# A change to a kernel

A Trainium2 kernel in raw Bass for eight cores. Each change is traced through the code before it is run; then its result is given, and at the end why.

## The inputs

From the reference program:

~~~python
kernel_name = 'mk_prb_d1_jaxref_1024_9348d3'
~~~

The reference program's inputs, by name, type and shape, before any split over the cores:

~~~text
L0_attn_h_t: float32 [8, 2048, 1024]
L0_attn_W_DQ: float32 [1024, 32]
L0_attn_b_DQ: float32 [32]
L0_attn_W_UQ: float32 [32, 1024]
L0_attn_b_UQ: float32 [1024]
L0_attn_W_DKV: float32 [1024, 32]
L0_attn_b_DKV: float32 [32]
L0_attn_W_UK: float32 [32, 1024]
L0_attn_b_UK: float32 [1024]
L0_attn_W_UV: float32 [32, 1024]
L0_attn_b_UV: float32 [1024]
L0_attn_W_QR: float32 [32, 256]
L0_attn_b_QR: float32 [256]
L0_attn_W_KR: float32 [1024, 32]
L0_attn_b_KR: float32 [32]
L0_attn_W_O: float32 [1024, 1024]
L0_attn_b_O: float32 [1024]
L0_ffn_router_w: float32 [8, 1024]
L0_ffn_router_b: float32 [8]
L0_ffn_temperature: float32 [1]
L0_ffn_wg: float32 [8, 1024, 2048]
L0_ffn_wp: float32 [8, 1024, 2048]
L0_ffn_wo: float32 [8, 2048, 1024]
~~~

## The kernel

This version passes the check below. Parts that the changes do not touch are left out, as marked.

~~~python
import math
import contextlib
import numpy as np
import ml_dtypes
import concourse.bass as bass
import concourse.mybir as mybir
F32 = mybir.dt.float32
BF16 = mybir.dt.bfloat16
F16 = mybir.dt.float16
I32 = mybir.dt.int32
AF = mybir.ActivationFunctionType
ALU = mybir.AluOpType
AX = mybir.AxisListType
D = 1024
DC = 32
DHR = 32
H = 8
DK = 128
E = 8
FF = 2048
EPS = 1e-5
SC = 1.0 / math.sqrt(DK + DHR)
CAP = 544
TC = 512
REG = 2048
ZMAX = 1e25
NW = 12
KB, KR, KT, KE, KV, KP, KI, KO, KD, KW = 0, 1, 9, 10, 34, 50, 51, 179, 307, 339
KF = KW + 768
BF = ml_dtypes.bfloat16
XSLOTS = 16
SEM_NAMES = (["qc", "qk", "qwo", "qc2", "xw", "sc", "as"]
             + ["x%d" % i for i in range(XSLOTS)]
             + ["ys%d" % i for i in range(8)] + ["xs%d" % i for i in range(5)] + ["al%d" % i for i in range(4)] + ["yg%d" % i for i in range(5)]
             + ["w%d" % i for i in range(NW)]
             + ["t_pre", "t_tr", "t_pj", "t_tm", "t_q", "t_s", "t_pv", "t_uz", "t_gt", "t_wp",
                "t_x", "t_r", "t_hr", "s_rr", "v_rr", "v_hr", "t_g", "t_p", "t_o", "t_wf", "t_y",
                "v_pre", "v_st", "v_nm", "v_tr", "v_tm", "v_q", "v_uz", "v_rz", "v_un", "v_g", "v_t",
                "v_h", "v_x", "v_ea", "v_y", "v_pc", "v_zf", "v_wc", "v_ob", "v_ls", "p_mv", "p_wm", "v_tk", "s_tr", "v_fl", "v_fl2", "t_zf",
                "s_sd", "s_xn", "p_xn", "s_q", "s_pj", "s_ex", "s_g", "s_relu", "s_uz", "v_er", "v_yb", "t_cb", "v_wl", "s_rs", "p_r"]
             + ["r_z", "r_x", "r_xn", "r_sc", "r_sl", "r_xs", "r_w", "r_wo", "r_tx", "r_vx", "r_tg", "r_tp", "r_sr", "r_vh",
                "r_to", "r_so", "r_st", "r_tq", "r_vq", "r_ts", "r_vm", "r_se", "r_te", "r_ve", "r_tu", "r_vz",
                "r_vu", "r_tn", "r_vn", "r_ty", "r_g", "r_pr", "r_vc", "r_vy", "r_y"])
GPOS = {-1: [("T1", 0)], 1: [("B1", 0)], 2: [("C", 0), ("PJ", 2)], 5: [("C", 1), ("PJ", 3)], 8: [("C", 2)], 15: [("RK", 0)], 22: [("LS", 0)]}
GSLOT = {("T1", 0): (0,), ("B1", 0): (0,), ("C", 0): (0,)}
def gate_steps(n):
    return GPOS.get(n, [])
V_TILES = [8, 10, 12, 13, 14, 15]
P_TILES = [3, 6, 9, 12, 14]
TOK_BANK = (3, 4, 3, 3)
def normed(i):
    np_ = len([x for x in P_TILES if x <= i])
    return np_, i + 1 - np_
def copied(i):
    nv = len([x for x in V_TILES if x <= i])
    return nv, i + 1 - nv
UNIT_OF = {_e: _e + 1 for _e in range(7)}
K1 = 1
QPOS = 12
XFRONT = {15: (0, 1), 16: (2, 3, 4)}
LWFT = 5
JORD = (0, 4, 1, 2, 3)
XAT = ((0,), (1,), (2, 3), (4,), ())
GFT = ((1, 2, 3, 4, 5), (10, 11, 12, 13, 14))
YB = {3: 0, 4: 1, 5: 2, 7: 3}
WE = 2
WFT = (9, 10, 11)
CFT = 12
YFT = (5, 6)
def key_tiles(e):
    if e not in UNIT_OF:
        return []
    return list(range(K1 if e == 0 else 0, 16))
def next_unit(e):
    return UNIT_OF.get(e + 1)
def projected(e, ft):
    if e not in YB or ft not in YFT:
        return []
    i = 4 * YB[e] + 2 * YFT.index(ft)
    return [i, i + 1]
def plan():
    where, before, last, order = {}, {}, {}, [0, 1, 2, 3]
    def use(u, allowed):
        k = [x for x in order if x in allowed][0]
        order.remove(k)
        order.append(k)
        where[u], before[u], last[k] = k, last.get(k), u
    use(("Q", 0), (2,))
    use(("S", 0), (2,))
    for g in gate_steps(-1):
        use(g, GSLOT[g])
    for n in range(16 + K1):
        if n % 16 == 0:
            use(("U", n // 16), (3,))
        for n2 in (2 * n, 2 * n + 1):
            if n2 >= 1:
                use(("S", n2), (0, 1, 2))
            for g in gate_steps(n2):
                use(g, GSLOT.get(g, (0, 1, 2)))
        if n == QPOS:
            use(("Q", 1), (0, 1, 2))
        for j in XFRONT.get(n, ()):
            use(("X", 0, j), (0, 1, 2))
    for e in range(E):
        u = UNIT_OF.get(e)
        kts = key_tiles(e)
        if u is not None and e >= 1:
            use(("U", u), (3,))
        for ft in range(16):
            g, p = ("G", e, ft), ("P", e, ft)
            use(p, (0, 1, 2))
            where[g], before[g] = where[p], before[p]
            if before[p] is not None and before[p][0] == "P":
                before[g] = ("G",) + before[p][1:]
            if ft < len(kts):
                for p in range(2):
                    use(("S", 32 * u + 2 * kts[ft] + p), (0, 1, 2))
            if ft % 8 == 7:
                use(("R", e, ft // 8), (0, 1, 2))
            if e == WE and ft in WFT:
                use(("W", WFT.index(ft)), (0, 1, 2))
            if e == WE and ft == CFT:
                use(("CB", 0), (0, 1, 2))
            if e == 0 and ft == LWFT:
                use(("LW", 0), (0, 1, 2))
            for i in projected(e, ft):
                use(("Y", i), (0, 1, 2))
        for q in range(5):
            use(("O", e, q), [k for k in (0, 1, 2) if q != 1 or k != where[("O", e, 0)]])
            if q == 0:
                use(("H", e), (0, 1, 2))
            if q == 2 and next_unit(e) is not None:
                use(("Q", next_unit(e)), (0, 1, 2))
            if e + 1 < E:
                for j in XAT[q]:
                    use(("X", e + 1, j), [k for k in ((0, 1, 2, 3) if q >= 2 else (0, 1, 2)) if k != where[("O", e, q)]])
    return where, before
def freed(use):
    k, i = use[0], use[1]
    if k == "Q":
        return ("v_q", i) if i >= 1 else ("s_q", 1)
    if k == "S":
        return "s_ex", i + 1
    if k == "U":
        return ("v_uz", 2 * i) if i >= 1 else ("s_uz", 2)
    if k == "T1":
        return "v_g", 6
    if k == "B1":
        return "v_g", 8
    if k == "C":
        return "v_g", 11 + 6 * i
    if k == "PJ":
        return "s_pj", 2 * i + 2
    if k == "RK":
        return "v_t", 20
    if k == "LS":
        return "v_ls", 3
    if k == "LW":
        return "v_wl", 1
    if k == "W":
        return "v_pre", (7, 8, 10)[i]
    if k == "CB":
        return "v_pre", 11
    if k == "Y":
        return "v_y", i + 1
    if k == "X":
        return "v_x", 5 * i + use[2] + 1
    if k == "R":
        return "v_rr", 2 * i + use[2] + 1
    if k == "H":
        return "v_hr", i + 1
    if k == "G":
        return "s_relu", 16 * i + use[2] + 1
    if k == "P":
        return "v_h", 16 * i + use[2] + 1
    if JORD[use[2]] == 4:
        return "v_er", 2 * i + 1
    return "v_ea", 5 * i + use[2] + 1
def build_nc(T):
    NT = T // 128
    NB = T // 512
    WHERE, BEFORE = plan()
    nc = bass.Bass("TRN2", target_bir_lowering=False)
    dx = nc.dram_tensor("x", [T, D], F32, kind="ExternalInput").ap()
    dy = nc.dram_tensor("y", [T, D], F32, kind="ExternalOutput").ap()
    dw = {}
    for nm, shp in [("wo_attn", [H * DK, D]), ("wg", [E, D, FF]), ("wp", [E, D, FF]), ("wexp", [E, FF, D]),
                    ("pw", [33, 4 * D]), ("pq", [33, H * DHR]), ("bo", [D]), ("pk", [128, KF])]:
        dw[nm] = nc.dram_tensor(nm, shp, F32, kind="ExternalInput").ap()
    dw["pb"] = nc.dram_tensor("pb", [128, 512], BF16, kind="ExternalInput").ap()
    dxn = nc.dram_tensor("xn_rows", [T, D // 2], I32, kind="Internal").ap()
    dxs2 = nc.dram_tensor("xs_all", [E * REG, D], BF16, kind="Internal").ap()
    dor2 = nc.dram_tensor("out_all", [E * REG, D], F32, kind="Internal").ap()
    with contextlib.ExitStack() as stack:
        en = stack.enter_context
        S = {}
        for nm, shp, dt in [
            ("cb", [128, 512], BF16), ("cf", [128, KW], F32), ("tok", [128, NT, 1], F32), ("io", [128, 5], F16), ("rb16", [128, 2 * NT], F16),
            ("wcat", [128, 8, 104], BF16),
# ... lines 200 to 213 left out
        ]:
            S[nm] = en(nc.sbuf_tensor("s_" + nm, shp, dt)).ap()
        pb = en(nc.psum_tensor("psum8", [128, 4096], F32)).ap()
        pbf = pb.bitcast(BF16)
        m = {s: en(nc.semaphore("sem_" + s)) for s in SEM_NAMES}
# ... lines 219 to 237 left out
        WO = S["yg"].rearrange("p a b -> p (a b)").bitcast(BF16).rearrange("p (c d) -> p c d", d=D)
# ... lines 239 to 273 left out
        def bank(b, w=512):
            return pb[:, b * 512: b * 512 + w]
        def bankb(b, w=1024):
            return pbf[:, b * 1024: b * 1024 + w]
        def slot(k):
            return pb[:, k * 1024:(k + 1) * 1024]
        @block.sync
        def _(q):
            def load_x(i):
                q.dma_start(out=xin[:, i % XSLOTS, :], in_=dx[i * 128:(i + 1) * 128, :]).then_inc(m["x%d" % (i % XSLOTS)], 16)
# ... lines 284 to 291 left out
            def store_y(i):
                q.wait_ge(m["p_r"], i + 1)
                q.dma_start(out=dy[i * 128:(i + 1) * 128, :], in_=xin[:, i, :]).then_inc(m["ys%d" % (i // 2)], 16)
            def store_xn(i):
                np_, ns = normed(i)
                if i in P_TILES:
                    q.wait_ge(m["p_xn"], np_)
                else:
                    q.wait_ge(m["s_xn"], ns)
                q.dma_start(out=dxn[i * 128:(i + 1) * 128, :], in_=xn[:, i, :].bitcast(I32)).then_inc(m["xw"], 16)
# ... lines 302 to 410 left out
            def rows_of_y(i):
                np_, ns = normed(i)
                if i in P_TILES:
                    g.wait_ge(m["p_xn"], np_)
                else:
                    g.wait_ge(m["s_xn"], ns)
                g.tensor_scalar(xin[:, i, :], xin[:, i, :], S["rsd"][:, i, 1:2], S["nmr"][:, i:i + 1],
                                ALU.mult, ALU.add).then_inc(m["p_r"], 1)
# ... lines 419 to 515 left out
        def _(t):
            def keep_busy(n, b):
                for _ in range(n):
                    t.matmul(bank(b), warm[:, 0:128], warm[:, 128:640], start=True, stop=True)
# ... lines 520 to 534 left out
            def prep_g():
                t.wait_ge(m["v_pre"], 5)
                for h in range(H):
                    mm = t.matmul(pb[64:97, 4 * 512 + h * 34:4 * 512 + h * 34 + 33], wuqT[:, h, 0:33],
                                  wukT[:, h, 0:33], start=True, stop=True)
                mm.then_inc(m["t_pre"], 1)
            def copied_tile(j):
                nv, ns = copied(j)
                if j in V_TILES:
                    t.wait_ge(m["v_tr"], nv)
                else:
                    t.wait_ge(m["s_tr"], ns)
            def token_major(j):
                B = j // 4
# ... lines 549 to 601 left out
            def take_q0():
                t.wait_ge(m["v_tm"], 4)
                q_proj(0)
            def scores(u, kt, p):
                n2 = 2 * (16 * u + kt) + p
                k = take(("S", n2))
                if kt == 0 and p == 0:
                    if u == 0:
                        t.wait_ge(m["s_q"], 1)
                    else:
                        t.wait_ge(m["v_q"], u)
                if u == 0 and kt % 4 == 0 and p == 0:
                    t.wait_ge(m["s_pj"], 2 * (kt // 4) + 2)
                for c in range(4):
                    o = kt * 128 + 32 * c
                    t.matmul(bank(2 * k)[32 * c:32 * c + 32, :], S["P96"][0:64, o:o + 32], S["qt"][0:64, u % 2, p, :],
                             start=True, stop=True)
                    mm = t.matmul(bank(2 * k + 1)[32 * c:32 * c + 32, :], S["kk2"][64:128, o:o + 32],
                                  S["qt"][64:128, u % 2, p, :], start=True, stop=True)
                mm.then_inc(m["t_s"], 1)
# ... lines 622 to 653 left out
            token_major(NT - 1)
            def values(u, kt):
                n = 16 * u + kt
                t.wait_ge(m["s_ex"], 2 * n + 2)
                if kt == 0:
                    take(("U", u))
                    if u == 0:
                        t.wait_ge(m["v_tm"], 2 * NB)
                for b, w in ((6, S["ckt"][:, kt, :]), (7, S["onesb"][:, 0:32])):
                    for j in range(4):
                        mm = t.matmul(pb[32 * j:32 * j + 32, b * 512:(b + 1) * 512], w,
                                      S["Eb"][:, (2 * n + j // 2) % 4, (j % 2) * 512:(j % 2 + 1) * 512],
                                      start=(kt == 0), stop=(kt == 15))
                mm.then_inc(m["t_pv"], 1)
            def out_proj(i):
                k = take(("Y", i))
                t.wait_ge(m["v_un"], 2 * (i // 4) + 2)
                for dh in range(2):
                    for gg in range(2):
                        mm = t.matmul(bank(2 * k + dh), S["un"][:, gg, i * 128:(i + 1) * 128],
                                      S["wpr"][:, gg, dh * 512:(dh + 1) * 512], start=(gg == 0), stop=(gg == 1))
                mm.then_inc(m["t_y"], 1)
            def bias_everywhere():
                k = take(("CB", 0))
                t.wait_ge(m["v_pre"], 10)
                for dh in range(2):
                    mm = t.matmul(bank(2 * k + dh), S["onesb"][32 * dh:32 * dh + 1, :], S["c0"][32 * dh:32 * dh + 1, :],
                                  start=True, stop=True)
                mm.then_inc(m["t_cb"], 1)
            def bias_rows(b, sem):
                for dh in range(2):
                    mm = t.matmul(bank(b + dh), S["onesb"][32 * dh:32 * dh + 1, :], S["c0"][32 * dh:32 * dh + 1, :],
                                  start=False, stop=True)
                mm.then_inc(m[sem], 1)
            def out_weights(i):
# ... lines 689 to 700 left out
                mm.then_inc(m["t_wp"], 1)
            def gating(n2):
                for nm, it in gate_steps(n2):
                    if nm == "T1":
                        k = take((nm, it))
# ... lines 706 to 717 left out
                        t.wait_ge(m["v_g"], 10 + 6 * it)
                        t.matmul(pb[:, k * 1024:k * 1024 + 8], S["onesf"], cs[:, 2, :],
                                 start=True, stop=True).then_inc(m["t_gt"], 1)
                    if nm == "PJ":
                        project(it, 2 * take((nm, it)))
                    if nm == "RK":
                        k = take((nm, it))
                        t.wait_ge(m["v_t"], 15)
                        o = k * 1024
                        t.matmul(pb[:, o:o + 128], S["ltri"], S["selb"], start=True, stop=False)
                        for sh in range(1, NT):
                            t.matmul(pb[:, o + 8 * sh:o + 128], S["onesb"], S["selb"][:, 0:128 - 8 * sh],
                                     start=False, stop=(sh == NT - 1))
                        t.wait_ge(m["v_t"], 17)
                        t.matmul(pb[:, o + 512:o + 520], S["onesb"], S["cnt"], start=True, stop=True
                                 ).then_inc(m["t_gt"], 1)
                    if nm == "LS":
                        k = take((nm, it))
                        for j in range(2 * NT):
                            if j == 0:
                                t.wait_ge(m["v_ob"], 2)
                            if j == NT:
                                t.wait_ge(m["v_ob"], 3)
                            mm = t.matmul(pb[:, k * 1024:k * 1024 + 40], obh[:, :, j], obv[:, j, :],
                                          start=(j == 0), stop=(j == 2 * NT - 1))
                        mm.then_inc(m["t_gt"], 1)
            def weight_lists():
                k = take(("LW", 0))
                t.wait_ge(m["v_pc"], 12)
                for j in range(2 * NT):
                    mm = t.matmul(pb[:, k * 1024:k * 1024 + 120], obh[:, :, j], obw[:, j, :],
                                  start=(j == 0), stop=(j == 2 * NT - 1))
                mm.then_inc(m["t_gt"], 1)
            def x_tile(e, j):
                k = take(("X", e, j))
                t.wait_ge(m["xs%d" % j], 16 * (e + 1))
                r = 128 if j < 4 else 32
                for c in range(8):
                    mm = t.transpose(bankb(2 * k)[:, c * 128:c * 128 + r], xsb[0:r, j, c:D:8], S["eyeb"][0:r, 0:r])
                mm.then_inc(m["t_x"], 1)
            gating(-1)
            for n in range(16 + K1):
                for p in range(2):
                    if n or p:
                        scores(n // 16, n % 16, p)
                    gating(2 * n + p)
                if n == QPOS:
                    q_proj(1)
                for j in XFRONT.get(n, ()):
                    x_tile(0, j)
                if n > 0:
                    values((n - 1) // 16, (n - 1) % 16)
            values(1, K1 - 1)
            def up(e, ft, i, nm, sem):
                k = take((nm, e, ft))
                for c in range(8):
                    wi = 4 * (ft // 8) + 2 * i + c // 4
                    if ft % 8 == 0 and c % 4 == 0:
                        t.wait_ge(m["w%d" % wi], 16 * (e + 1))
                    wt = ring[:, wi, :].rearrange("p (c f) -> p c f", c=4)
                    mm = t.matmul(bank(2 * k + i), wt[:, c % 4, (ft % 8) * 128:(ft % 8 + 1) * 128], S["xT"][:, c, 0:TC],
                                  start=(c == 0), stop=(c == 7))
                mm.then_inc(m[sem], 1)
            def up_rest(e, hf):
                k = take(("R", e, hf))
                for c in range(8):
                    for g4 in range(4):
                        wt = ring[:, 4 * hf + 2 * (g4 // 2) + c // 4, :].rearrange("p (c f) -> p c f", c=4)
                        mm = t.matmul(pb[32 * g4:32 * g4 + 32, 2 * k * 512:(2 * k + 1) * 512], S["xT"][:, c, TC:CAP],
                                      wt[:, c % 4, (g4 % 2) * 512:(g4 % 2 + 1) * 512], start=(c == 0), stop=(c == 7))
                mm.then_inc(m["t_r"], 1)
            def hidden_rest(e):
                k = take(("H", e))
                t.wait_ge(m["v_rr"], 2 * e + 2)
                for b in range(4):
                    mm = t.transpose(bankb(2 * k)[:, b * 128:(b + 1) * 128], S["hr"][:, b * 128:(b + 1) * 128], S["eyeb"])
                mm.then_inc(m["t_hr"], 1)
            def down(e, q):
                k = take(("O", e, q))
                j = JORD[q]
                for f in range(16):
                    if q == 0:
                        if f % 4 == 0:
                            t.wait_ge(m["w%d" % (8 + f // 4)], 16 * (e + 1))
                        t.wait_ge(m["v_h"], 16 * e + f + 1)
                        if f == 8:
                            hidden_rest(e)
                    wt = ring[:, 8 + f // 4, :].rearrange("p (f d) -> p f d", f=4)
                    for dh in range(2):
                        mm = t.matmul(pb[:, (2 * k + dh) * 512:(2 * k + dh + 1) * 512],
                                      hT[:, f, j * 128:(j + 1) * 128], wt[:, f % 4, dh * 512:(dh + 1) * 512],
                                      start=(f == 0), stop=(f == 15))
                    if q == 4 and f % 4 == 3 and f < 15:
                        mm.then_inc(m["t_wf"], 1)
                mm.then_inc(m["t_o"], 1)
            def down_last(e, q):
                k = take(("O", e, q))
                j = JORD[q]
                for dh in range(2):
                    for f in range(16):
                        wt = ring[:, 8 + f // 4, :].rearrange("p (f d) -> p f d", f=4)
                        mm = t.matmul(pb[:, (2 * k + dh) * 512:(2 * k + dh + 1) * 512],
                                      hT[:, f, j * 128:(j + 1) * 128], wt[:, f % 4, dh * 512:(dh + 1) * 512],
                                      start=(f == 0), stop=(f == 15))
                    mm.then_inc(m["t_o"], 1)
            def down_rest(e, q):
                k = take(("O", e, q))
                t.wait_ge(m["v_hr"], e + 1)
                for f4 in range(4):
                    wt = ring[:, 8 + f4, :].rearrange("p (f d) -> p f d", f=4)
                    for dh in range(2):
                        for g4 in range(4):
                            mm = t.matmul(pb[32 * g4:32 * g4 + 32, (2 * k + dh) * 512:(2 * k + dh + 1) * 512],
                                          hT[:, 4 * f4 + g4, 512:544], wt[:, g4, dh * 512:(dh + 1) * 512],
                                          start=(f4 == 0), stop=(f4 == 3))
                mm.then_inc(m["t_o"], 1)
            def range_flag():
                t.wait_ge(m["v_zf"], 3)
                t.wait_ge(m["v_uz"], 14)
                t.matmul(bank(6)[0:1, 0:1], cs[:, 0, 3:4], S["onesf"][:, 0:1], start=True, stop=True).then_inc(m["t_zf"], 1)
            for e in range(E):
                u = UNIT_OF.get(e)
                kts = key_tiles(e)
                t.wait_ge(m["v_x"], 5 * (e + 1))
                for ft in range(16):
                    up(e, ft, 0, "G", "t_g")
                    up(e, ft, 1, "P", "t_p")
                    if ft < len(kts):
                        scores(u, kts[ft], 0)
                        scores(u, kts[ft], 1)
                    if 0 < ft <= len(kts):
                        values(u, kts[ft - 1])
                    if ft % 8 == 7:
                        up_rest(e, ft // 8)
                    if ft == 15 and len(kts) == 16:
                        values(u, 15)
                    if e == WE and ft in WFT:
                        out_weights(WFT.index(ft))
                    if e == WE and ft == CFT:
                        bias_everywhere()
                    if e == 0 and ft == LWFT:
                        weight_lists()
                    for i in projected(e, ft):
                        out_proj(i)
                for q in range(5):
                    if JORD[q] == 4:
                        down_rest(e, q)
                    elif 5 * e + q == 5 * E - 1:
                        down_last(e, q)
                    else:
                        down(e, q)
                    if q == 2 and next_unit(e) is not None:
                        q_proj(next_unit(e))
                    if e + 1 < E:
                        for j in XAT[q]:
                            x_tile(e + 1, j)
                    elif q == 0:
                        range_flag()
            t.wait_ge(m["v_fl"], 1)
            bad = t.value_load(S["fl"][0:1, 1:2])
            with t.If(bad > 0):
                for b in range(E * 4):
                    t.wait_ge(m["r_xs"], 16 * (b + 1))
                    if b >= 1:
                        t.wait_ge(m["r_so"], 4 * b)
                    for j in range(4):
                        for c in range(8):
                            mm = t.transpose(bankb(j)[:, c * 128:(c + 1) * 128], rxs[:, j, c:D:8], S["eyeb"])
                    mm.then_inc(m["r_tx"], 1)
                    t.wait_ge(m["r_vx"], b + 1)
                    for ft in range(16):
                        n = 16 * b + ft
                        if n >= 1:
                            t.wait_ge(m["r_vh"], n)
                        if ft % 4 == 0:
                            t.wait_ge(m["r_w"], 16 * (8 * b + 2 * (ft // 4) + 2))
                        for i, sem in ((0, "r_tg"), (1, "r_tp")):
                            wt = rwc[:, i, :].rearrange("p (c f) -> p c f", c=8)
                            for c in range(8):
                                mm = t.matmul(bank(i), wt[:, c, (ft % 4) * 128:(ft % 4 + 1) * 128], S["xT"][:, c, 0:512],
                                              start=(c == 0), stop=(c == 7))
                            mm.then_inc(m[sem], 1)
                    t.wait_ge(m["r_vh"], 16 * (b + 1))
                    t.wait_ge(m["r_wo"], 16 * 4 * (b + 1))
                    for j in range(4):
                        n = 4 * b + j
                        if n >= 1:
                            t.wait_ge(m["r_so"], n)
                        for f in range(16):
                            wt = rwc[:, 2 + f // 4, :].rearrange("p (f d) -> p f d", f=4)
                            for dh in range(2):
                                mm = t.matmul(bank(2 + dh), hT[:, f, j * 128:(j + 1) * 128],
                                              wt[:, f % 4, dh * 512:(dh + 1) * 512], start=(f == 0), stop=(f == 15))
                        mm.then_inc(m["r_to"], 1)
                for i in range(NT):
                    for h in range(H):
                        n = H * i + h
                        if n >= 1:
                            t.wait_ge(m["r_vu"], n)
                        if n == 0:
                            t.wait_ge(m["r_so"], 16 * E)
                        qs = S["P96"][64:97, i * 128:(i + 1) * 128]
                        t.matmul(pb[0:64, 4 * 512:4 * 512 + 128], S["Gt"][64:97, h, :], qs, start=True, stop=True)
                        t.matmul(pb[0:1, 5 * 512:5 * 512 + 128], S["gcst"][64:97, h:h + 1], qs, start=True, stop=True
                                 ).then_inc(m["r_tq"], 1)
                        t.wait_ge(m["r_vq"], 2 * n + 2)
                        for k in range(4):
                            t.matmul(bank(k), rqs[0:64, :], S["P96"][0:64, k * 512:(k + 1) * 512], start=True, stop=False)
                            mm = t.matmul(bank(k), rcs[0:1, :], rrl[0:1, :], start=False, stop=True)
                        mm.then_inc(m["r_ts"], 1)
                        t.wait_ge(m["r_se"], n + 1)
                        for k in range(NT):
                            mm = t.transpose(bankb(4 + k // 8)[:, (k % 8) * 128:(k % 8 + 1) * 128],
                                             rE[:, k * 128:(k + 1) * 128], S["eyeb"])
                        mm.then_inc(m["r_te"], 1)
                        t.wait_ge(m["r_ve"], n + 1)
                        for k in range(NT):
                            mm = t.matmul(bank(6, 32), rET[:, k, :], S["ckt"][:, k, :], start=(k == 0), stop=(k == NT - 1))
                        mm.then_inc(m["r_tu"], 1)
                    t.wait_ge(m["r_vu"], H * (i + 1))
                    for gg in range(2):
                        mm = t.transpose(bankb(7)[:, gg * 128:(gg + 1) * 128], run[:, gg * 128:(gg + 1) * 128], S["eyeb"])
                    mm.then_inc(m["r_tn"], 1)
                    t.wait_ge(m["r_vn"], i + 1)
                    for dh in range(2):
                        for gg in range(2):
                            t.matmul(bank(4 + dh), S["un"][:, gg, i * 128:(i + 1) * 128],
                                     S["wpr"][:, gg, dh * 512:(dh + 1) * 512], start=(gg == 0), stop=False)
                    bias_rows(4, "r_ty")
                    t.wait_ge(m["r_vy"], i + 1)
        @block.vector
        def _(v):
            v.memset(S["epsc"], EPS).then_inc(m["v_pre"], 1)
            v.memset(S["P96"][96:97, :], 1.0).then_inc(m["v_pre"], 1)
            def joint_weights():
                v.wait_ge(m["qc2"], 2 * 16)
                for k in range(3):
                    v.tensor_copy(S["wcat"][:, :, 8 + 32 * k:40 + 32 * k], wst[:, k, :].rearrange("p (c w) -> p c w", c=8)
                                  ).then_inc(m["v_wc"], 1)
            def prep_evac():
                v.wait_ge(m["t_pre"], 2)
                v.tensor_copy(S["wcat"][:, :, 0:8], bankb(4)[:, 0:64].rearrange("p (c e) -> p c e", c=8)
                              ).then_inc(m["v_pre"], 1)
                v.tensor_copy(wuqT[:, :, 0:33], bankb(4)[:, 64:336].rearrange("p (h c) -> p h c", h=8)[:, :, 0:33]
                              ).then_inc(m["v_pre"], 1)
                v.wait_ge(m["t_pre"], 3)
                v.tensor_copy(wukT[:, :, 0:33], bankb(5)[:, 0:272].rearrange("p (h c) -> p h c", h=8)[:, :, 0:33])
                v.tensor_copy(wuvT[:, :, 0:33], bankb(5)[:, 272:544].rearrange("p (h c) -> p h c", h=8)[:, :, 0:33]
                              ).then_inc(m["v_pre"], 1)
            def prep_g():
                v.wait_ge(m["t_pre"], 4)
                gps = pb[64:97, 4 * 512:4 * 512 + 272].rearrange("p (h c) -> p h c", h=8)
                v.tensor_copy(S["Gt"][64:97, :, 0:32], gps[:, :, 0:32])
                v.tensor_copy(S["gcst"][64:97, :], gps[:, :, 32:33].squeeze(2)).then_inc(m["v_pre"], 1)
            tp = S["tmpB"]
            def temperature():
                v.tensor_scalar_max(tp[:, 1:2], S["cf"][:, KT:KT + 1], 0.1).then_inc(m["v_t"], 1)
                v.wait_ge(m["v_t"], 1)
                v.reciprocal(tp[:, 2:3], tp[:, 1:2]).then_inc(m["v_t"], 1)
                v.wait_ge(m["v_t"], 2)
                v.tensor_scalar(S["rbB"], S["cf"][:, KR:KR + 8], tp[:, 2:3], None, ALU.mult).then_inc(m["v_t"], 1)
                v.tensor_scalar(S["tok"].squeeze(2), S["cf"][:, KV:KV + NT], 128.0, S["cf"][:, KP:KP + 1], ALU.mult, ALU.add
                                ).then_inc(m["v_tk"], 1)
                v.tensor_copy(S["io"], iob[:, 0:5]).then_inc(m["v_tk"], 1)
            def stats(i):
                v.wait_ge(m["x%d" % i], 16)
                for k in range(2):
                    v.bn_stats(S["bst"][:, i % 4, 6 * k:6 * k + 6], xin[:, i, k * 512:(k + 1) * 512]
                               ).then_inc(m["v_st"], 1)
            def inverse_deviation(i):
                v.wait_ge(m["s_sd"], i + 1)
                v.reciprocal(S["rsd"][:, i, 0:1], S["rsd"][:, i, 1:2]).then_inc(m["v_nm"], 1)
            def mean_and_variance(i):
                v.wait_ge(m["v_st"], 3 * i + 2)
                v.bn_aggr(S["mv"][:, i, :], S["bst"][:, i % 4, :]).then_inc(m["v_st"], 1)
            def shift_and_scale(i):
                v.wait_ge(m["v_nm"], 2 * i + 1)
                v.tensor_scalar_add(S["rsd"][:, i, 1:2], S["rsd"][:, i, 0:1], 1.0)
                v.tensor_scalar(S["nmr"][:, i:i + 1], S["mv"][:, i, 0:1], S["rsd"][:, i, 0:1], -1.0, ALU.mult, ALU.mult
                                ).then_inc(m["v_nm"], 1)
            def evac_x(i):
                v.wait_ge(m["t_tr"], i + 1)
                B, j = i // 4, i % 4
                if B >= 2:
                    v.wait_ge(m["t_pj"], B - 1)
                o = (0, 1, 6, 7)[i % 4]
                v.tensor_copy(xbk[B % 2][:, :, j * 128:(j + 1) * 128], bankb(o).rearrange("p (c t) -> p c t", c=8)
                              ).then_inc(m["v_tr"], 1)
            def evac_tm(B):
                v.wait_ge(m["t_tm"], B + 1)
                tm = pb[:, TOK_BANK[B] * 512:TOK_BANK[B] * 512 + 160].rearrange("p (j c) -> p j c", j=4)
                v.scalar_tensor_tensor(lav[:, 4 * B:4 * B + 4, :], tm[:, :, 0:8], tp[:, 2:3],
                                       S["rbB"].unsqueeze(1).broadcast_to([128, 4, 8]), ALU.mult, ALU.add).then_inc(m["v_tm"], 1)
                v.tensor_tensor(S["ckt"][:, 4 * B:4 * B + 4, :], tm[:, :, 8:40],
                                S["cf"][:, KD:KD + 32].unsqueeze(1).broadcast_to([128, 4, 32]), ALU.add).then_inc(m["v_tm"], 1)
# ... lines 1013 to 1035 left out
            def b8(a):
                return a.broadcast_to([128, NT, 8])
            def over_tiles(a):
                return a.unsqueeze(1).broadcast_to([128, NT, 8])
# ... lines 1040 to 1077 left out
                def after():
                    v.wait_ge(m["v_t"], n[0])
                def done(ins):
                    ins.then_inc(m["v_t"], 1)
                    n[0] += 1
# ... lines 1083 to 1161 left out
            def lists_of(k):
                o = k * 1024
                v.wait_ge(m["t_gt"], 7)
                v.tensor_scalar(S["lst"], pb[:, o:o + 40], -1.0, 0.0, ALU.add, ALU.max).then_inc(m["v_ls"], 1)
            def scatter_lists(k):
                o = k * 1024
                v.tensor_scalar(S["lz"], pb[:, o:o + 40], 0.0, float(2 * T), ALU.is_equal, ALU.mult).then_inc(m["v_ls"], 1)
                v.wait_ge(m["v_ls"], 2)
                v.scalar_tensor_tensor(S["lsts"], pb[:, o:o + 40], -1.0, S["lz"], ALU.add, ALU.add).then_inc(m["v_ls"], 1)
# ... lines 1171 to 1181 left out
            def spread_pieces():
                pc = S["pc"]
                v.wait_ge(m["v_pc"], 6)
                for p in range(3):
                    v.tensor_tensor(opc[p], S["oh"].rearrange("p k (i e) -> p (k i) e", e=8),
                                    pc[:, p, :].unsqueeze(2).broadcast_to([128, 2 * NT, 8]), ALU.mult).then_inc(m["v_pc"], 1)
            def piece_columns(p):
                v.wait_ge(m["v_pc"], 7 + p)
                v.tensor_tensor(obw[:, :, 40 * p:40 * p + 40].rearrange("p j (e a) -> p j e a", a=5),
                                opc[p].unsqueeze(3).broadcast_to([128, 2 * NT, 8, 5]),
                                oa.unsqueeze(2).broadcast_to([128, 2 * NT, 8, 5]), ALU.mult).then_inc(m["v_pc"], 1)
            def slot_weights(k):
                v.wait_ge(m["t_gt"], 8)
                v.tensor_reduce(S["wl"], pb[:, k * 1024:k * 1024 + 120].rearrange("p (q c) -> p c q", q=3), axis=AX.X,
                                op=ALU.add).then_inc(m["v_wl"], 1)
                v.wait_ge(m["v_wl"], 1)
                v.tensor_scalar(S["wl"], S["wl"], 1.0 / 32768.0, None, ALU.mult).then_inc(m["v_wl"], 1)
            def evac_q(u, k):
                v.wait_ge(m["t_q"], u + 1)
                v.tensor_copy(S["qt"][:, u % 2, :, :].rearrange("p a b -> p (a b)"), slot(k)).then_inc(m["v_q"], 1)
            def copy_unit(u):
                v.wait_ge(m["t_pv"], 16 * (u + 1))
                v.wait_ge(m["v_un"], u)
                v.wait_ge(m["v_rz"], 2 * u)
                v.tensor_copy(S["ucp"], bank(6)).then_inc(m["v_uz"], 1)
                v.tensor_copy(S["zcp"], bank(7)).then_inc(m["v_uz"], 1)
            def invert_sums(u):
                if u >= 1:
                    v.wait_ge(m["v_uz"], 2 * u)
                else:
                    v.wait_ge(m["s_uz"], 2)
                v.reciprocal(S["rz"], S["zcp"]).then_inc(m["v_rz"], 1)
            def normalize_unit(u):
                qb, gg = u // 2, u % 2
                v.wait_ge(m["v_rz"], 2 * u + 1)
                v.tensor_tensor(S["un"][:, gg, qb * 512:(qb + 1) * 512], S["ucp"], S["rz"], ALU.mult
                                ).then_inc(m["v_un"], 1)
                v.reduce_max(S["zst"][:, u:u + 1], S["zcp"], axis=AX.X)
                v.tensor_reduce(S["zst"][:, 8 + u:9 + u], S["zcp"], axis=AX.X, op=ALU.min).then_inc(m["v_rz"], 1)
# ... lines 1221 to 1248 left out
            def add_projection(i):
                v.wait_ge(m["v_pre"], 11)
                v.wait_ge(m["al%d" % (i % 4)], 16 * (i // 4 + 1))
                v.tensor_tensor(yg[i % 4], yg[i % 4], c0b, ALU.add).then_inc(m["v_yb"], 1)
                v.wait_ge(m["v_yb"], i + 1)
                v.wait_ge(m["t_y"], i + 1)
                v.tensor_tensor(yg[i % 4], yg[i % 4], slot(WHERE[("Y", i)]), ALU.add).then_inc(m["v_y"], 1)
# ... lines 1256 to 1272 left out
            def evac_rows(e, j):
                k = WHERE[("X", e, j)]
                r = 128 if j < 4 else 32
                v.wait_ge(m["t_x"], 5 * e + j + 1)
                v.tensor_copy(S["xT"][:, :, j * 128:j * 128 + r], bankb(2 * k).rearrange("p (c t) -> p c t", c=8)[:, :, 0:r]
                              ).then_inc(m["v_x"], 1)
            def range_sums():
                v.reduce_max(cs[:, 0, 0:1], S["zst"][:, 0:8], axis=AX.X).then_inc(m["v_zf"], 1)
                v.tensor_reduce(cs[:, 0, 1:2], S["zst"][:, 8:16], axis=AX.X, op=ALU.min).then_inc(m["v_zf"], 1)
                v.wait_ge(m["v_zf"], 2)
                v.tensor_scalar(cs[:, 0, 0:1], cs[:, 0, 0:1], ZMAX, None, ALU.is_gt)
                v.tensor_scalar(cs[:, 0, 2:3], cs[:, 0, 1:2], 1.0 / ZMAX, None, ALU.is_lt).then_inc(m["v_fl2"], 1)
                v.wait_ge(m["v_fl2"], 1)
                v.tensor_tensor(cs[:, 0, 3:4], cs[:, 0, 0:1], cs[:, 0, 2:3], ALU.add).then_inc(m["v_zf"], 1)
            def set_flag():
                v.tensor_scalar(gs[0:1, 0, 6:7], gs[0:1, 0, 7:8], float(CAP), None, ALU.is_gt).then_inc(m["v_fl2"], 1)
                v.wait_ge(m["t_zf"], 1)
                v.wait_ge(m["v_fl2"], 2)
                v.tensor_tensor(gs[0:1, 0, 5:6], gs[0:1, 0, 6:7], bank(6)[0:1, 0:1], ALU.add).then_inc(m["v_fl2"], 1)
                v.wait_ge(m["v_fl2"], 3)
                v.tensor_scalar(S["fl"][0:1, 1:2], gs[0:1, 0, 5:6], 1.0, None, ALU.min).then_inc(m["v_fl"], 1)
            def rest_product(e, hf):
                o = WHERE[("R", e, hf)] * 1024
                hr = S["hr"][64 * hf:64 * hf + 64, :]
                v.wait_ge(m["s_rr"], 2 * e + hf + 1)
                v.tensor_tensor(hr, hr, pb[64:128, o:o + 512], ALU.mult).then_inc(m["v_rr"], 1)
            def hidden_rest(e):
                v.wait_ge(m["t_hr"], e + 1)
                v.tensor_copy(hT[:, :, TC:CAP].rearrange("p (b k) t -> p k b t", k=4),
                              bankb(2 * WHERE[("H", e)], 512).rearrange("p (k b t) -> p k b t", k=4, b=4)
                              ).then_inc(m["v_hr"], 1)
            for j in range(5):
                evac_rows(0, j)
            for e in range(E):
                for ft in range(16):
# ... lines 1308 to 1325 left out
                    if e == 0 and ft == 8:
                        normalize_unit(0)
                    if e == WE and ft in WFT:
                        weights(WFT.index(ft))
                    if e == WE and ft == CFT:
                        v.wait_ge(m["t_cb"], 1)
                        v.tensor_copy(c0b, slot(WHERE[("CB", 0)])).then_inc(m["v_pre"], 1)
                    for i in projected(e, ft):
                        add_projection(i)
                    if e + 1 == E and ft == 10:
                        range_sums()
                hidden_rest(e)
                for q in range(5):
                    add_expert(e, q)
                    if q == 2 and next_unit(e) is not None:
                        evac_q(next_unit(e), WHERE[("Q", next_unit(e))])
                    if e + 1 < E:
                        for j in XAT[q]:
                            evac_rows(e + 1, j)
                    elif q == 0:
                        set_flag()
                    if q == 0 and e in UNIT_OF:
                        copy_unit(UNIT_OF[e])
                    if q == 2 and e in UNIT_OF:
                        invert_sums(UNIT_OF[e])
                        normalize_unit(UNIT_OF[e])
            v.wait_ge(m["v_fl"], 1)
            bad = v.value_load(S["fl"][0:1, 1:2])
            with v.If(bad > 0):
                v.wait_ge(m["sc"], 80 * E - 16)
                n = 5 * (E - 1) + JORD[4]
                v.tensor_scalar(S["lsts"][:, n:n + 1], S["lsts"][:, n:n + 1], 0, T, ALU.mult, ALU.add
                                ).then_inc(m["r_sl"], 1)
                v.memset(rzr, 0.0).then_inc(m["r_sl"], 1)
                v.memset(rrl, 1.0).then_inc(m["r_sl"], 1)
                v.tensor_tensor(gk, S["rk"].rearrange("p (i e) -> p i e", e=8),
                                S["ec"][:, 2:3, :].broadcast_to([128, NT, 8]), ALU.add).then_inc(m["r_sl"], 1)
                v.wait_ge(m["r_sl"], 4)
                v.tensor_tensor(gexv, oh1, gk, ALU.mult).then_inc(m["r_sl"], 1)
                v.tensor_tensor(lav, oh2, gk, ALU.mult).then_inc(m["r_sl"], 1)
                v.wait_ge(m["r_sl"], 6)
                v.reduce_sum(gs[:, :, 0:1], gexv, axis=AX.X).then_inc(m["r_sl"], 1)
                v.reduce_sum(gs[:, :, 1:2], lav, axis=AX.X).then_inc(m["r_sl"], 1)
                v.wait_ge(m["r_sl"], 8)
                v.tensor_copy(rsl.rearrange("p k i -> p i k"), gs[:, :, 0:2]).then_inc(m["r_sl"], 1)
                for b in range(E * 4):
                    v.wait_ge(m["r_tx"], b + 1)
                    for j in range(4):
                        ins = v.tensor_copy(S["xT"][:, :, j * 128:(j + 1) * 128], bankb(j).rearrange("p (c t) -> p c t", c=8))
                    ins.then_inc(m["r_vx"], 1)
                    for ft in range(16):
                        n = 16 * b + ft
                        v.wait_ge(m["r_sr"], n + 1)
                        v.wait_ge(m["r_tp"], n + 1)
                        v.tensor_tensor(hT[:, ft, 0:512], S["rl"][:, 0, 0:512], bank(1), ALU.mult).then_inc(m["r_vh"], 1)
                for i in range(NT):
                    for h in range(H):
                        n = H * i + h
                        v.wait_ge(m["r_tq"], n + 1)
                        v.tensor_copy(rqs[0:64, :], pb[0:64, 4 * 512:4 * 512 + 128]).then_inc(m["r_vq"], 1)
                        v.tensor_copy(rcs[0:1, :], pb[0:1, 5 * 512:5 * 512 + 128]).then_inc(m["r_vq"], 1)
                        v.wait_ge(m["r_ts"], n + 1)
                        v.reduce_max(rst[:, 0:1], pb[:, 0:T], axis=AX.X).then_inc(m["r_vz"], 1)
                        v.wait_ge(m["r_vz"], 2 * n + 1)
                        v.tensor_scalar(rst[:, 1:2], rst[:, 0:1], -SC, None, ALU.mult).then_inc(m["r_vm"], 1)
                        v.wait_ge(m["r_te"], n + 1)
                        v.tensor_copy(rET.rearrange("p k q -> p (k q)"), pbf[:, 4 * 1024:6 * 1024]).then_inc(m["r_ve"], 1)
                        v.reciprocal(rst[:, 3:4], rst[:, 2:3]).then_inc(m["r_vz"], 1)
                        v.wait_ge(m["r_tu"], n + 1)
                        v.wait_ge(m["r_vz"], 2 * n + 2)
                        if h == 0 and i >= 1:
                            v.wait_ge(m["r_tn"], i)
                        v.tensor_scalar(run[:, h * 32:(h + 1) * 32], bank(6, 32), rst[:, 3:4], None, ALU.mult
                                        ).then_inc(m["r_vu"], 1)
                    v.wait_ge(m["r_tn"], i + 1)
                    v.tensor_copy(S["un"][:, :, i * 128:(i + 1) * 128], bankb(7)[:, 0:256].rearrange("p (k q) -> p k q", k=2)
                                  ).then_inc(m["r_vn"], 1)
                    v.wait_ge(m["r_pr"], i + 1)
                    v.wait_ge(m["r_g"], 32 * (i + 1))
                    xt = rgx[:, 0, :]
                    for k in range(2):
                        if k == 1:
                            v.wait_ge(m["r_vc"], 2 * i + 1)
                        v.scalar_tensor_tensor(xt, rgg[:, k, :], S["w12"][:, k, i:i + 1], xt, ALU.mult, ALU.add
                                               ).then_inc(m["r_vc"], 1)
                    v.wait_ge(m["r_vc"], 2 * i + 2)
                    v.wait_ge(m["r_ty"], i + 1)
                    v.tensor_tensor(xt, xt, pb[:, 4 * 512:6 * 512], ALU.add).then_inc(m["r_vy"], 1)
        @block.scalar
        def _(s):
            def evac_pj(B):
                if B == 0:
                    s.wait_ge(m["qc2"], 2 * 16)
                b = 2 if B < 2 else 2 * WHERE[("PJ", B)]
                s.wait_ge(m["t_pj"], B + 1)
                s.activation(out=S["P96"][0:96, B * 512:(B + 1) * 512], in_=pb[0:96, b * 512:(b + 1) * 512],
                             func=AF.Identity, bias=S["bcat"]).then_inc(m["s_pj"], 1)
                s.activation(out=S["kk2"][64:128, B * 512:(B + 1) * 512], in_=pb[0:64, b * 512:(b + 1) * 512],
                             func=AF.Identity, bias=S["bcat"][0:64, :]).then_inc(m["s_pj"], 1)
            def evac_x(i):
                s.wait_ge(m["t_tr"], i + 1)
                B, j = i // 4, i % 4
                if B >= 2:
                    s.wait_ge(m["t_pj"], B - 1)
                o = (0, 1, 6, 7)[i % 4]
                s.activation(out=xbk[B % 2][:, :, j * 128:(j + 1) * 128],
                             in_=bankb(o).rearrange("p (c t) -> p c t", c=8), func=AF.Copy).then_inc(m["s_tr"], 1)
            def sqrt(i):
                if i == 0:
                    s.wait_ge(m["v_pre"], 1)
                s.wait_ge(m["v_st"], 3 * i + 3)
                s.activation(out=S["rsd"][:, i, 1:2], in_=S["mv"][:, i, 1:2], func=AF.Sqrt, bias=S["epsc"]
                             ).then_inc(m["s_sd"], 1)
            sqrt(0)
            sqrt(1)
            for i in range(NT):
                if i + 2 < NT:
                    sqrt(i + 2)
                if i not in P_TILES:
                    s.wait_ge(m["v_nm"], 2 * i + 2)
                    s.activation(out=xn[:, i, :], in_=xin[:, i, :], func=AF.Identity, bias=S["nmr"][:, i:i + 1],
                                 scale=S["rsd"][:, i, 0:1]).then_inc(m["s_xn"], 1)
                if i >= 2 and i - 2 not in V_TILES:
                    evac_x(i - 2)
                if i in (9, 12):
                    evac_pj((9, 12).index(i))
            s.wait_ge(m["t_q"], 1)
            s.activation(out=S["qt"][:, 0, :, :].rearrange("p a b -> p (a b)"), in_=slot(WHERE[("Q", 0)]), func=AF.Copy
                         ).then_inc(m["s_q"], 1)
            s.activation(out=S["tmpB"][:, 3:4], in_=S["epsc"], func=AF.Exp)
            def exp(n2):
                s.wait_ge(m["t_s"], n2 + 1)
                s.activation(out=S["Eb"][:, n2 % 4, :], in_=slot(WHERE[("S", n2)]), func=AF.Exp, scale=SC
                             ).then_inc(m["s_ex"], 1)
            def gate_exp(wait):
                s.wait_ge(m["v_g"], wait)
                s.activation(out=S["gex"], in_=S["la"], func=AF.Exp).then_inc(m["s_g"], 1)
            for n2 in range(32 + 2 * K1):
                exp(n2)
                if n2 == 0:
                    gate_exp(2)
                if n2 == 1:
                    gate_exp(8)
                if n2 in (2, 5):
                    evac_pj(2 if n2 == 2 else 3)
                if n2 == 33:
                    s.wait_ge(m["t_pv"], 16)
                    s.activation(out=S["ucp"], in_=bank(6), func=AF.Copy).then_inc(m["s_uz"], 1)
                    s.activation(out=S["zcp"], in_=bank(7), func=AF.Copy).then_inc(m["s_uz"], 1)
            for e in range(E):
                u = UNIT_OF.get(e)
                kts = key_tiles(e)
                for ft in range(16):
                    k = WHERE[("G", e, ft)]
                    n = 16 * e + ft
                    s.wait_ge(m["t_g"], n + 1)
                    if n >= 2:
                        s.wait_ge(m["v_h"], n - 1)
                    s.activation(out=S["rl"][:, n % 2, :], in_=bank(2 * k), func=AF.Relu).then_inc(m["s_relu"], 1)
                    if ft < len(kts):
                        exp(32 * u + 2 * kts[ft])
                        exp(32 * u + 2 * kts[ft] + 1)
                    if ft % 8 == 7:
                        hf = ft // 8
                        s.wait_ge(m["t_r"], 2 * e + hf + 1)
                        s.activation(out=S["hr"][64 * hf:64 * hf + 64, :], in_=bank(2 * WHERE[("R", e, hf)])[0:64, :],
                                     func=AF.Relu).then_inc(m["s_rr"], 1)
                q = JORD.index(4)
                s.wait_ge(m["t_o"], 5 * e + q + 1)
                if e + 1 < E:
                    s.wait_ge(m["t_x"], 5 * (e + 1) + 2)
                s.activation(out=rs, in_=slot(WHERE[("O", e, q)])[64:128, :], func=AF.Copy).then_inc(m["s_rs"], 1)
            s.wait_ge(m["v_fl"], 1)
            bad = s.value_load(S["fl"][0:1, 1:2])
            with s.If(bad > 0):
                s.wait_ge(m["r_sl"], 9)
                for i in range(NT):
                    s.wait_ge(m["r_x"], 16 * (i + 1))
                    if i >= 1:
                        s.wait_ge(m["r_sc"], 32 * i)
                    s.activation(out=rxn, in_=rgx[:, 0, :], func=AF.Identity, bias=S["nmr"][:, i:i + 1],
                                 scale=S["rsd"][:, i, 0:1]).then_inc(m["r_xn"], 1)
                for b in range(E * 4):
                    for ft in range(16):
                        n = 16 * b + ft
                        s.wait_ge(m["r_tg"], n + 1)
                        if n >= 1:
                            s.wait_ge(m["r_vh"], n)
                        s.activation(out=S["rl"][:, 0, 0:512], in_=bank(0), func=AF.Relu).then_inc(m["r_sr"], 1)
                    for j in range(4):
                        n = 4 * b + j
                        s.wait_ge(m["r_to"], n + 1)
                        if n >= 1:
                            s.wait_ge(m["r_st"], 16 * n)
                        s.activation(out=S["yg"][:, 0, :], in_=pb[:, 2 * 512:4 * 512], func=AF.Copy).then_inc(m["r_so"], 1)
                for n in range(NT * H):
                    s.wait_ge(m["r_vm"], n + 1)
                    s.activation(out=rE, in_=pb[:, 0:T], func=AF.Exp, bias=rst[:, 1:2], scale=SC,
                                 accum_out=rst[:, 2:3]).then_inc(m["r_se"], 1)
    return nc
def make_in_map(x_core, inputs):
    f32 = np.float32
    mm = {"x": np.ascontiguousarray(np.asarray(x_core, f32))}
    key = {
        "wo_attn": "L0_attn_W_O", "bo": "L0_attn_b_O",
        "wg": "L0_ffn_wg", "wp": "L0_ffn_wp", "wexp": "L0_ffn_wo",
    }
    for k, src in key.items():
        mm[k] = np.ascontiguousarray(np.asarray(inputs[src], f32))
    def arr(nm):
        return np.asarray(inputs[nm], f32)
    eye, ones = np.eye(128, dtype=f32), np.ones((128, 128), f32)
    iota = np.broadcast_to(np.arange(128, dtype=f32)[None], (128, 128))
    mm["pb"] = np.concatenate([eye, ones, np.triu(ones, 1), iota], axis=1).astype(BF)
    pk = np.zeros((128, KF), f32)
    for k, nm in enumerate(("W_DKV", "W_KR", "W_DQ")):
        pk[:, KW + 256 * k:KW + 256 * (k + 1)] = arr("L0_attn_" + nm).reshape(128, 256)
        pk[32 * k:32 * (k + 1), KB] = arr("L0_attn_b_" + nm[2:])
    pk[:, KR:KR + 8] = arr("L0_ffn_router_b")[None]
    pk[:, KT] = arr("L0_ffn_temperature")[0]
    pk[:, KE:KE + 24] = np.concatenate([8.0 - np.arange(8), float(CAP) * np.arange(8), float(REG) * np.arange(8)])[None]
    pk[:, KV:KV + 16] = np.arange(16)[None]
    pk[:, KP] = np.arange(1, 129)
    pk[:, KI:KI + 128] = eye
    pk[:, KO:KO + 128] = ones
    pk[:, KD:KD + 32] = arr("L0_attn_b_DKV")[None]
    mm["pk"] = pk
    pw = np.zeros((33, 4, D), f32)
    for k, nm in enumerate(("UQ", "UK", "UV")):
        pw[0:32, k] = arr("L0_attn_W_" + nm)
        pw[32, k] = arr("L0_attn_b_" + nm)
    pw[0:8, 3] = arr("L0_ffn_router_w")
    mm["pw"] = pw.reshape(33, 4 * D)
    mm["pq"] = np.concatenate([arr("L0_attn_W_QR"), arr("L0_attn_b_QR")[None]], axis=0)
    return mm
def kernel(**inputs):
    from concourse.bass_utils import run_bass_kernel_spmd
    x = np.asarray(inputs["L0_attn_h_t"], np.float32)
    B, T, _ = x.shape
    nc = build_nc(T)
    in_maps = [make_in_map(x[b], inputs) for b in range(B)]
    res = run_bass_kernel_spmd(nc, in_maps, core_ids=list(range(B)))
    return np.stack([np.asarray(r["y"], np.float32) for r in res.results], axis=0)
~~~

## The check

Each version is built for the chip and then run in the instruction-level simulator with its race detector on. The run must end, and the outputs must be finite and agree with the reference within bounds. A version can fail by a data race, a semaphore race, a deadlock, NaN or inf, wrong values, a read of memory that it has not written, or a refusal by the build. The simulator fills memory that was never written with NaN and refuses most reads of bytes that still belong to an earlier tile.

## Change 1, to the kernel above

~~~diff
--- before.py
+++ after.py
@@ -64,9 +64,9 @@
 GFT = ((1, 2, 3, 4, 5), (10, 11, 12, 13, 14))
 YB = {3: 0, 4: 1, 5: 2, 7: 3}
 WE = 2
-WFT = (9, 10, 11)
-CFT = 12
-YFT = (5, 6)
+WFT = (9, 11, 13)
+CFT = 15
+YFT = (5, 7)
 def key_tiles(e):
     if e not in UNIT_OF:
         return []
@@ -845,8 +845,10 @@
                     if ft < len(kts):
                         scores(u, kts[ft], 0)
                         scores(u, kts[ft], 1)
-                    if 0 < ft <= len(kts):
-                        values(u, kts[ft - 1])
+                    if ft % 2 == 1:
+                        for i in (ft - 2, ft - 1):
+                            if 0 <= i < len(kts):
+                                values(u, kts[i])
                     if ft % 8 == 7:
                         up_rest(e, ft // 8)
                     if ft == 15 and len(kts) == 16:
~~~

### Trace

1. The diff, in order.
 - `WFT = (9, 11, 13)` moves `out_weights(1)` and `out_weights(2)`, with their vector-side `weights`, from steps 10 and 11 to 11 and 13 of expert 2.
 - `CFT = 15` moves `bias_everywhere` and the copy into `c0b` to the last step of expert 2.
 - `YFT = (5, 7)` moves the second pair of `out_proj` calls from step 6 to step 7, for the experts in `YB`.
 - The tensor loop now issues `values` only on odd `ft`, for indices `ft - 2` and `ft - 1`. This touches the reads of `S["Eb"]` (four slots, `n2 % 4`), banks 6 and 7, `s_ex` and `t_pv`.

2. Do the moved constants keep `plan()` and the tensor queue in step? In `plan()` each step goes P, S, S, R, W, CB, LW, Y. The tensor loop goes `up`, `scores`, `up_rest`, `out_weights`, `bias_everywhere`, `weight_lists`, `out_proj`. At `ft` 7 R precedes Y on both sides, and at 15 R precedes CB on both. Both sides read the same tuples, so the slot rotation agrees.

3. Are the preparation steps still finished before use? `bias_everywhere` has `t.wait_ge(m["v_pre"], 10)`, which `freed` assigns to W index 2, now at step 13, before 15. The copy gives `v_pre` 11, and `add_projection` begins with `v.wait_ge(m["v_pre"], 11)` in expert 3 at the earliest. `out_proj` still runs i = 4·YB, +1 at step 5 and +2, +3 at step 7, so `t_y` keeps its order. The bodies of `out_weights`, `weights`, `gather_y` and `take` are left out in whole or part, and nothing is claimed of them.

4. Is every key tile still summed once? For expert 0, `kts` is 1..15. At `ft` 1 only index 0 qualifies, at 3 indices 1 and 2, at 9 indices 7 and 8, at 15 indices 13 and 14. That is fifteen tiles. For a later expert with 16 tiles, the line `if ft == 15 and len(kts) == 16` adds tile 15. `start=(kt == 0)` still comes first and `stop=(kt == 15)` last, and `t_pv` still reaches 16(u+1) for `copy_unit`. No hang follows: `values` waits for `s_ex` 2n+2, whose exps depend only on scores already issued.

5. What protects an `Eb` slot from being overwritten before `values` has read it? `exp(n2)` writes `S["Eb"][:, n2 % 4, :]` after `s.wait_ge(m["t_s"], n2 + 1)` alone; it has no wait on `t_pv`. The guard within the loops is the tensor queue: the Trainium skill states that matmuls complete in program order, so `t_s` covers whatever `values` was issued before those scores. Tile n uses slots 2n and 2n+1 modulo 4, the same as tile n-2. `values` of n-2 must therefore precede `scores` of n.

6. Old order: step `ft-1` issued `values(ft-2)`, so step `ft` was covered. New order at an even step, `ft = 4`: step 3 issued indices 1 and 2, so index 2 precedes scores 4, which holds. At `ft = 1` of expert 0 the tile is 2 (n = 18), and `values(1, K1 - 1)` for n = 16 was issued before the expert loop, so this holds too.

7. At `ft = 3` of expert 0 the scores are for tile 4, n = 20, n2 = 40 and 41, slots 0 and 1. `values` for `kts[1]` = 2, n = 18, reads n2 = 36 and 37, also slots 0 and 1, and is issued after those scores. Once `t_s` is 41, the scalar engine may run `exp(40)` into slot 0 while the matmuls of n = 18 read it.

8. Does another wait order them? `values` waits `s_ex >= 38`, met before `exp(40)` starts. The scalar loop waits on `t_g`, `v_h`, `t_s`, none of which needs `values` of n = 18. The `take` for S concerns the score banks through `s_ex`, not `Eb`. The write and read are unordered, and this repeats at each odd step from 3, such as step 9 (indices 9 and 7) and step 15 (15 and 13, where both exist).

9. Weighing: the `Eb` conflict exists on every pass from expert 0, step 3. Wrong softmax sums would follow, but the race detector meets the unordered scalar write and tensor read first. The moved constants show no fault in the printed lines. The forecast is a data race.

Verdict before the run: it fails with a data race (chance of passing: 3 in 100).

### Result

The version failed with a data race.

~~~text
RaceCondition: Single-core race (core 0)
WRITE(s_Eb) without proper synchronization with prior op READ(s_Eb) which is PE instruction #1034, but this WRITE is only synchronized with PE instructions through #1021.
Prior Instruction I-3282 :  PE Matmult out=[dt.float32@psum8_set+3584:[[4096, 32], [1, 512]]] in=[dt.bfloat16@s_Eb_set:[[4096, 128], [1, 512]], dt.bfloat16@s_cb_set+128:[[512, 128], [1, 32]]] start_tensor_calc=False stop_tensor_calc=False tile_size=(128, 32) tile_position=(0, 0) 
Current Instruction I-36464 : ACT Activation out=[dt.bfloat16@s_Eb_set:[[4096, 128], [1, 1024]]] in=[dt.float32@psum8_set:[[4096, 128], [1, 1024]], 0, 0.07905694150420949, 0] func=ActivationFunctionType.Exp  update:S[sem_s_ex]++1
~~~

## Trying a fix

Step 7 found this fault: the read of `s_Eb`, PE #1034 into `psum8_set+3584` (bank 7), is a `values` matmul, and the unordered write is an `exp`, covered only through #1021. Each odd step's `values` pair must precede its `scores`; moving the block keeps the pairing.

~~~diff
--- before.py
+++ after.py
@@ -843,11 +843,11 @@
                     up(e, ft, 0, "G", "t_g")
                     up(e, ft, 1, "P", "t_p")
-                    if ft < len(kts):
-                        scores(u, kts[ft], 0)
-                        scores(u, kts[ft], 1)
                     if ft % 2 == 1:
                         for i in (ft - 2, ft - 1):
                             if 0 <= i < len(kts):
                                 values(u, kts[i])
+                    if ft < len(kts):
+                        scores(u, kts[ft], 0)
+                        scores(u, kts[ft], 1)
                     if ft % 8 == 7:
                         up_rest(e, ft // 8)
~~~

Index ft-2 is now issued before the scores of index ft: in the same step when ft is odd, one step earlier when even. The waits on `s_ex` concern scores of earlier steps, so no cycle forms, and the order of `take` for rotating slots is unchanged. The remaining risk lies in the moved constants, whose staging and gather lines are partly left out. A pass is likely. Chance of passing: 86 in 100.

The patched version passed the check.

The run confirms that the move removes the race and that the moved constants bring no other fault the check sees; the patched version was not run on a chip. It cures the fault and keeps the paired issue. The cause's "must precede its `scores`" holds for index `ft - 2` alone: index `ft - 1` lies in the other two slots. Ordering it first too gives up queueing the odd step's scores ahead of that `s_ex` wait.

## Why change 1 failed

The rule, from the code: `exp(n2)` rewrites `S["Eb"][:, n2 % 4, :]` after the `t_s` wait alone, so `values` of tile n-2 has to stand before the scores of tile n on the PE queue. The old `values(u, kts[ft - 1])` at step `ft` gave that order.

A chip would be exposed too (not run): by the Trainium skill's overview page, "Trainium Architecture — The Big Picture", engines run in parallel and unsynchronised access to the same memory is a real hazard, so new exponentials may enter an older tile's sums.

The trace in hindsight. The forecast of a data race was right. Steps 5 and 7 decided it, and both hold. The instruction count fits expert 0, `ft = 3`: after #1021 come the 8 matmuls of `scores(u, 4, 1)`, then 4 of `values` into bank 6, and #1034 is the first into bank 7. Step 8's "The scalar loop waits on `t_g`, `v_h`, `t_s`" is incomplete: it also waits on `t_r`, `t_o` and `t_x`. At `ft = 3` none of those comes before `exp(40)`, so the finding stands. Step 8 also speaks of `take`, whose body is left out. Step 4's "whose exps depend only on scores already issued" is incomplete as well: in the expert loop each `exp` also stands behind a `Relu` that waits on `t_g` and, from step 2 of expert 0 on, on `v_h`. The run of change 1 stopped at the race, so it does not test that step's claim that no hang follows. The moved constants raised no fault in the run of the patched version.

To carry over. When a consumer's issue is delayed in a queue whose order alone guarded a small ring buffer, list, for each reuse of a slot, whether the last reader is issued before the instruction whose semaphore releases the next writer.
